# A change to a kernel

A Trainium2 kernel in raw Bass for eight cores. Each change is traced through the code before it is run; then its result is given, and at the end why.

## The inputs

From the reference program:

~~~python
kernel_name = 'mk_xattn_seq_d2_seqx_r8_2a8e5c'
~~~

The reference program's inputs, by name, type and shape, before any split over the cores:

~~~text
x: float32 [128, 64, 128]
ctx_768: float32 [128, 64, 96]
mask_BxS2_if1: int32 [128, 64]
L0_xattn_wq1: float32 [1024, 128]
L0_xattn_wk1: float32 [1024, 128]
L0_xattn_wv1: float32 [1024, 128]
L0_xattn_wo1: float32 [128, 1024]
L0_xattn_bo1: float32 [128]
L0_xattn_wq2: float32 [1024, 128]
L0_xattn_wk2: float32 [1024, 96]
L0_xattn_wv2: float32 [1024, 96]
L0_xattn_wo2: float32 [128, 1024]
L0_xattn_bo2: float32 [128]
L0_xattn_w_geglu: float32 [1024, 128]
L0_xattn_b_geglu: float32 [1024]
L0_xattn_w_ffout: float32 [128, 512]
L0_xattn_b_ffout: float32 [128]
L0_xattn_ln1_g: float32 [128]
L0_xattn_ln1_b: float32 [128]
L0_xattn_ln2_g: float32 [128]
L0_xattn_ln2_b: float32 [128]
L0_xattn_ln3_g: float32 [128]
L0_xattn_ln3_b: float32 [128]
L1_xattn_Wq: float32 [128, 1024]
L1_xattn_Wk: float32 [96, 1024]
L1_xattn_Wv: float32 [96, 1024]
L1_xattn_Wo: float32 [1024, 128]
L1_xattn_gamma: float32 [128]
L1_xattn_beta: float32 [128]
~~~

## The kernel

This version passes the check below. Parts that the changes do not touch are left out, as marked.

~~~python
from contextlib import ExitStack
import numpy as np
import concourse.bass as bass
from concourse import mybir
from concourse.alu_op_type import AluOpType as ALU
F32 = mybir.dt.float32
F32R = mybir.dt.float32r
I32 = mybir.dt.int32
ACT = mybir.ActivationFunctionType
AX_X = mybir.AxisListType.X
NCORES = 8
P = 128
ALL_NB, SEQ, D = 128, 64, 128
NB = ALL_NB // NCORES
CD = 96
BPG = 4
TOK = BPG * SEQ
TPG = TOK // P
NG = NB // BPG
ROWS = NB * SEQ
TILES = ROWS // P
FF = 4 * D
FC = FF // P
EPS = 1e-5
MASKED = -1e30
WARM_UP = 10
FIRST_FILL = 4
MASK_STEPS = 7
HALF = 512
class Attn:
    def __init__(self, name, first, heads, kw, ctx, scale):
        self.name, self.first, self.heads, self.kw, self.ctx, self.scale = name, first, heads, kw, ctx, scale
        self.narrow = heads == 16
        self.fills = ([0, 1, 2, 3], [4, 5, 6, 7]) if self.narrow else ([0, 1], [2, 3])
        self.wide = heads * SEQ
SELF = Attn("self", 0, 16, D, False, 64 ** -0.5)
CROSS = Attn("cross", NG, 16, CD, True, 64 ** -0.5)
LAST = Attn("last", 2 * NG, 8, CD, True, 128 ** -0.5)
STEPS = range(-2, LAST.first + NG + 2)
NARROW_UNITS = 2 * LAST.first
UNITS = 2 * (LAST.first + NG)
def attn(v):
    for a in (SELF, CROSS, LAST):
        if a.first <= v < a.first + NG:
            return a
    return None
def group(v):
    return v - attn(v).first
def unit_attn(u):
    return attn(u // 2) if 0 <= u < UNITS else None
def narrow(u):
    return 0 <= u < NARROW_UNITS
def scored(v, s):
    if s % 2 or not attn(v):
        return []
    if not attn(v + 1):
        return [2 * v, 2 * v + 1] if s == 0 else []
    return [2 * v + s // 2]
def scores_total(u):
    return 4 * min(u + 1, NARROW_UNITS) + 2 * max(u + 1 - NARROW_UNITS, 0)
def pv_total(u):
    return 4 * (u + 1)
FFN_NORM, END_NORM = 2 * NG, 3 * NG
LAST_STEP = LAST.first + NG - 1
def joined(v):
    return LAST_STEP - 1 <= v <= LAST_STEP
def norm_slots(m):
    if m < FFN_NORM:
        return (m - 2, 0), (m - 2, 1 if m < 2 else 2)
    ready = m - FFN_NORM + CROSS.first + 1 if m < END_NORM else m - END_NORM + LAST.first + 1
    if m < END_NORM:
        return (ready, 3), (ready + 1, 0)
    return ((ready, 3), (ready + 1, 1)) if ready < LAST_STEP else ((ready, 1), (ready + 1, 3))
NORMS = range(END_NORM + NG - 1)
TAIL_NORMS = range(END_NORM + NG - 1, END_NORM + NG + 1)
FFN_NORMS = range(FFN_NORM, END_NORM)
STATS_AT = {norm_slots(m)[0]: m for m in NORMS}
ROWS_AT = {norm_slots(m)[1]: m for m in NORMS}
ONES_AT = {(LAST.first - 1, 2): 0, (LAST.first, 2): 1}
BIAS_AT = {(0, 0): 0, (0, 1): 1} | {(m - 2, 3): m for m in range(2, FFN_NORM)} | {(m - 2, 2): m for m in range(FFN_NORM, END_NORM)}
def norm_group(m):
    return NG - 1 if m in TAIL_NORMS else m % NG
def norm_tiles(m):
    return range(m - TAIL_NORMS[0], m - TAIL_NORMS[0] + 1) if m in TAIL_NORMS else range(TPG)
def stat_set(m):
    return 0 if m < END_NORM else 1 + norm_group(m)
def stats_total(m):
    return sum(len(norm_tiles(k)) + 1 for k in range(m)) + len(norm_tiles(m))
FOLDS = {(4, 0): [("fold_qk", 0), ("fold_qk", 1)], (5, 0): [("fold_last", 0), ("fold_last", 1)]}
def ffn_group(v):
    f = v - CROSS.first - 2
    return f if 0 <= f < NG else None
def fills(v, p):
    return [("query", v + 1, k) for k in attn(v + 1).fills[p]] if attn(v + 1) else []
def turns(u):
    return [("turn", u, h) for h in range(2 if narrow(u) else 1)] if unit_attn(u) else []
def late(v):
    return attn(v + 1) is LAST or attn(v) is LAST
def turned(v, s):
    u = 2 * v + s // 2
    return [u - 1] + ([u] if (v, s) == (LAST_STEP, 2) else []) if u < UNITS else []
def projected(v, p):
    return v - 1 if p == 1 and SELF.first <= v - 1 < LAST.first else None
def value_uses(u):
    return [("value", u, h) for h in range(2)] if unit_attn(u) else []
def first_half(v, s):
    p, u, f = s // 2, 2 * v + s // 2, ffn_group(v)
    turn = [use for w in turned(v, s) for use in turns(w)] if projected(v, p) is None else []
    uses = [("gate", f, 0), ("gate", f, 1)] if p == 1 and f is not None else []
    if (v, s) == (LAST_STEP, 2):
        return [("value", u, 0), *turns(u - 1), ("value", u, 1), *turns(u)]
    if late(v):
        if p == 0 and attn(v + 1) is LAST:
            uses.append(("head", v + 1))
        return uses + (value_uses(u) if p == 1 else []) + turn
    return uses + fills(v, p)[0:2] + turn + FOLDS.get((v, s), [])
def second_half(v, s):
    p, u, f = s // 2, 2 * v + s // 2, ffn_group(v)
    q, val, ffn = fills(v, p), value_uses(u), []
    if f is not None:
        ffn = [("up", f, 0), ("up", f, 1)] if p == 1 else [("ffn_head", f)]
    if late(v):
        uses = q[0:1] + ffn + q[1:2] if p == 1 else val + q + ffn
    elif p == 1:
        uses = q[2:3] + val[0:1] + ffn + q[3:4] + val[1:2]
    else:
        uses = q[2:3] + val[0:1] + q[3:4] + val[1:2] + ffn
    if p == 1 and attn(v + 2) in (SELF, CROSS):
        uses.append(("head", v + 2))
    w = projected(v, p)
    if w is not None:
        uses = [("proj", w), *(use for t in turned(v, s - 1) for use in turns(t)), *uses, ("back", w)]
    if p == 1 and f is not None:
        uses.append(("down", f))
    return uses
NORMED = {}
SPLIT_USES = ("head", "ffn_head", "fold_qk", "fold_last")
BANKS = 4
RING = {}
HIGHS = {}
# ... lines 141 to 148 left out
SELF_SPLITS, QK_SPLITS = 6, 4
COLS, BIAS_COL = 16, 8
SPLITS = {(0, 1): ("wo1", 0), (0, 2): ("wo1", 1), (0, 3): ("ctx", 0), (1, 0): ("ctx", 1), (1, 1): ("q", 0), (1, 2): ("k", 0), (1, 3): ("q", 1), (2, 0): ("k", 1),
          (2, 1): ("v", 0), (2, 3): ("v", 1), (3, 1): ("wg", 0), (3, 2): ("wg", 1),
          (4, 1): ("wo2", 0), (4, 3): ("wo2", 1)}
SPLIT_AT = {job: n for n, job in enumerate(SPLITS.values())}
PART = {"q": 0, "k": 8, "v": 16}
def on_act(use):
    if use[0] == "query":
        if attn(use[1]) is LAST:
            return use[2] == 0 or use[2] == 2 and ffn_group(use[1] - 1) is None
        return use[2] % 2 == 0 or use[1] > 0 or use[2] == 7
    if use[0] == "turn":
        return not narrow(use[1]) or use[2] == 0
    return use[0] == "value"
def matmul3(pe, out, w, v):
    (w_hi, w_lo), (v_hi, v_lo) = w, v
    pe.matmul(out, w_lo, v_hi, start=True, stop=False)
    pe.matmul(out, w_hi, v_lo, start=False, stop=False)
    return pe.matmul(out, w_hi, v_hi, start=False, stop=True)
def wait(eng, sem, value):
    if value > 0:
        eng.wait_ge(sem, value)
VECS = ("L1_xattn_gamma", "L1_xattn_beta", "L0_xattn_bo1", "L0_xattn_bo2", "L0_xattn_b_ffout")
NORM_COLS = ("ln1_g", "ln1_b", "ln2_g", "ln2_b", "ln3_g", "ln3_b")
def build(nc, t, out):
    with ExitStack() as stack:
        def sb(name, shape, dt=F32):
            return stack.enter_context(nc.sbuf_tensor(name, shape, dt))
        def sem(name):
            return stack.enter_context(nc.semaphore(name))
        def hi_lo(name, shape):
            return [sb(f"{name}_{n}", shape, F32R) for n in ("hi", "lo")]
        ps_s = stack.enter_context(nc.psum_tensor("ps_s", [P, 2 * HALF], F32))
        ps_o = stack.enter_context(nc.psum_tensor("ps_o", [P, 2 * HALF], F32))
        ps_ring = [stack.enter_context(nc.psum_tensor(f"ps_ring{i}", [P, HALF], F32)) for i in range(BANKS)]
# ... lines 185 to 193 left out
        xrow = sb("xrow", [P, 2, TPG, D])
# ... lines 195 to 224 left out
        first = sb("raw_a", [P, COLS + 24 * P])
        raw_a, raw_b = first[:, COLS:COLS + 24 * P], sb("raw_b", [P, 24 * P])
        norm_cols, cols = first[:, 0:len(NORM_COLS)], first[:, BIAS_COL:BIAS_COL + 2 * FC]
        def views(buf, *parts):
            found, at = [], 0
            for rows, k, n in parts:
                found.append(buf[0:rows, at:at + k * n].rearrange("p (k n) -> p k n", k=k))
                at += k * n
            return found
# ... lines 234 to 236 left out
        wo_last, wg_raw = views(raw_b, (P, 8, P), (P, 8, P))
        def normed(use):
            if use[0] == "ffn_head":
                return FFN_NORM + use[1]
            return None if attn(use[1]) is LAST else use[1]
        def scale_shift(m):
            at = 2 * (m // NG)
            return norm_cols[:, at:at + 1], norm_cols[:, at + 1:at + 2]
        def out_bias(m):
            return vecs[:, 2 + m // NG, :]
        x_first, x_second, x_rest = sem("x_first"), sem("x_second"), sem("x_rest")
        vecs_loaded, mask_loaded, ctx_loaded = sem("vecs_loaded"), sem("mask_loaded"), sem("ctx_loaded")
        scaled = sem("scaled")
# ... lines 250 to 257 left out
        ring_done, ring_high = sem("ring_done"), sem("ring_high")
# ... lines 259 to 264 left out
        centred, rows_ready, first_row, biased = sem("centred"), sem("rows_ready"), sem("first_row"), sem("biased")
        def ring_bank(use):
            return ps_ring[RING[use] % BANKS]
        def ring_release(use):
            return ring_free[RING[use] % BANKS]
        def ring_filled(eng, use):
            eng.wait_ge(ring_done, RING[use] + 1)
        def ring_empty(eng, use):
            wait(eng, ring_release(use), RING[use] // BANKS)
        def ring_read(eng, uses):
            for bank in range(BANKS):
                found = [RING[u] // BANKS for u in uses if RING[u] % BANKS == bank]
                if found:
                    eng.wait_ge(ring_free[bank], max(found) + 1)
        def last_bank(u):
            return ps_s if u == UNITS - 1 else ps_o
        def odd_total(g, tiles):
            return 2 * (g + 1 - (NG - 1) + tiles[0])
        def tokens(v, batch, n):
            return slice(group(v) * TOK + batch * SEQ, group(v) * TOK + (batch + n) * SEQ)
        def rows_of(g):
            return x[:, g * TPG:(g + 1) * TPG, :]
        def flat(rows):
            return rows.rearrange("p t d -> p (t d)")
        def split_job(job):
            name, c = job
            if name == "ctx":
                part = slice(512 * c, 512 * c + 512)
                return kt[0:CD, part], ct[0][0:CD, part], ct[1][0:CD, part]
            if name == "wg":
                return (w[:, 4 * c:4 * c + 4, :] for w in (wg_raw, *wg_t))
            if name in ("wo1", "wo2"):
                return (w[:, 4 * c:4 * c + 4, :] for w in (wo_raw, *wo_t["self" if name == "wo1" else "cross"]))
            at, rows = PART[name] + 4 * c, P if name == "q" else CD
            return (w[0:rows, at:at + 4, :] for w in (raw_cross, *w_split["cross"]))
        def self_split(n):
            return (w[:, 4 * n:4 * n + 4, :] for w in (raw_self, *w_split["self"]))
        def fold_parts(use):
            kind, c = use
            bank = ring_bank(use)
            if kind == "fold_qk":
                ps = bank[:, 0:4 * CD].rearrange("p (k r) -> p k r", k=4)
                mm = [(ps[:, k, :], wq_last[:, 4 * c + k, :], wk_last[:, 4 * c + k, :]) for k in range(4)]
                return ps, mm, [w[:, 4 * c:4 * c + 4, :] for w in fold_qk]
            ps = bank[0:CD, :].rearrange("p (k r) -> p k r", k=4)
            mm = [(ps[:, k, :], wv_last[:, 4 * c + k, :], wo_last[:, 4 * c + k, :]) for k in range(4)]
            return ps, mm, [w[0:CD, 4 * c:4 * c + 4, :] for w in fold_vo]
        def head_parts(use):
            ps = ring_bank(use)[:, 0:TOK]
            if use[0] == "ffn_head":
                return ps, [f[:, :] for f in fxt]
            return ps, [f[:, use[1] % 2, :] for f in xt]
        def ot_parts(u, e):
            at = u % 2 * P + e * SEQ
            return *(o[:, :, at:at + SEQ] for o in ot), ps_o[:, e * HALF:(e + 1) * HALF].rearrange("p (j q) -> p j q", j=8)
        LAST_FOLDS = [(n, c) for n in ("fold_qk", "fold_last") for c in range(2)]
        block = stack.enter_context(nc.Block())
        @block.sync
        def _(sp):
            xr = t["x"].rearrange("b s d -> (b s) d").rearrange("(t p) d -> p t d", p=P)
            orows = out.rearrange("b s d -> (b s) d").rearrange("(t p) d -> p t d", p=P)
            def chunks(name, c=0, n=8):
                return t[name].rearrange("p (k n) -> p k n", k=8)[:, c:c + n, :]
            sp.dma_start(rows_of(0), xr[:, 0:TPG, :]).then_inc(x_first, 16)
            for n in range(QK_SPLITS):
                at = slice(COLS + 4 * n * P if n else 0, COLS + (4 * n + 4) * P)
                sp.dma_start(first[:, at], t["wqk1"][:, at]).then_inc(self_loaded[n], 16)
            sp.wait_ge(self_loaded[QK_SPLITS - 2], 16)
            sp.dma_start(rows_of(1), xr[:, TPG:2 * TPG, :]).then_inc(x_second, 16)
            sp.wait_ge(self_loaded[QK_SPLITS - 1], 16)
            sp.dma_start(raw_self[:, 16:24, :], chunks("wv1")).then_inc(self_loaded[QK_SPLITS], 16)
            sp.dma_start(x[:, 2 * TPG:TILES, :], xr[:, 2 * TPG:TILES, :]).then_inc(x_rest, 16)
            sp.dma_start(flat(vecs[:]), t["vecs"]).then_inc(vecs_loaded, 16)
            sp.dma_start(wo_raw[:, :, :], chunks("wo1")).then_inc(wo_loaded, 16)
            sp.wait_ge(scores_done, scores_total(0))
            sp.dma_start(kt[0:CD, :], t["ctx"]).then_inc(ctx_loaded, 16)
            for name, at, rows in (("wq2", 0, P), ("wk2", 8, CD), ("wv2", 16, CD)):
                sp.dma_start(raw_cross[0:rows, at:at + 8, :], chunks(name)).then_inc(cross_loaded, 16)
            sp.wait_ge(scores_done, scores_total(2))
            sp.wait_ge(split_low, SPLIT_AT[("wo1", 1)] + 1)
            sp.dma_start(wo_raw[:, :, :], chunks("wo2")).then_inc(wo_loaded, 16)
            for e in range(2):
                sp.dma_start(mask_h[64 * e:64 * e + 64, :, :],
                             t["mask"].rearrange("(t e) s -> e t s", e=2)[e:e + 1].to_broadcast([64, TILES, SEQ]))\
                    .then_inc(mask_loaded, 16)
            sp.dma_start(mask_i, t["mask"].rearrange("(a b) s -> a (b s)", a=1)).then_inc(mask_loaded, 16)
            sp.dma_start(wf_t[:, :, :], t["w_ffout"].rearrange("p (k n) -> p k n", k=FC)).then_inc(ffn_loaded, 16)
            sp.wait_ge(scores_done, scores_total(4))
            sp.wait_ge(self_low, QK_SPLITS)
            sp.wait_ge(values_low, SELF_SPLITS - QK_SPLITS)
            for dst, name in ((wq_last, "wq3"), (wk_last, "wk3"), (wv_last, "wv3")):
                sp.dma_start(dst, chunks(name)).then_inc(last_loaded, 16)
            sp.wait_ge(split_low, SPLIT_AT[("v", 1)] + 1)
            for dst, name in ((wg_raw, "w_geglu"), (wo_last, "wo3")):
                sp.dma_start(dst, chunks(name)).then_inc(last_loaded, 16)
            for m in (*NORMS[END_NORM:], *TAIL_NORMS):
                g, tiles = norm_group(m), norm_tiles(m)
                sp.wait_ge(rows_ready, m + 1)
                sp.dma_start(orows[:, g * TPG + tiles[0]:g * TPG + tiles[-1] + 1, :], orow[:, g, tiles[0]:tiles[-1] + 1, :])\
                    .then_inc(out_sent, 16)
            sp.wait_ge(out_sent, 16 * (NG + 1))
        @block.tensor
        def _(pe):
            pe.wait_ge(ident_ready, 2)
            for _ in range(WARM_UP):
                pe.matmul(ps_o[:, 0:P], ident[:, :], ident[:, :], start=True, stop=True)
            def head(use):
                ring_empty(pe, use)
                if use[0] == "ffn_head":
                    m = FFN_NORM + use[1]
                elif attn(use[1]) is LAST:
                    ring_read(pe, [("down", group(use[1]))])
                    m = None
# ... lines 378 to 381 left out
                for k in range(TPG):
                    if m is not None and (m > 0 or k > 0):
                        pe.wait_ge(rows_ready, m + 1)
                    src = xrow[:, m % 2, k, :] if m is not None else x[:, group(use[1]) * TPG + k, :]
                    last = pe.transpose(ring_bank(use)[:, k * P:(k + 1) * P], src, ident[:, :])
                last.then_inc(ring_done, 1)
            def fold(use):
                pe.wait_ge(last_loaded, 16 * 5)
                ring_empty(pe, use)
                for o, w, v in fold_parts(use)[1]:
                    last = pe.matmul(o, w, v, start=True, stop=True)
                last.then_inc(ring_done, 1)
            def gate_or_up(use):
                kind, f, i = use
                if kind == "gate":
                    ring_read(pe, [("ffn_head", f)])
                    if f == 0:
                        pe.wait_ge(split_low, SPLIT_AT[("wg", 1)] + 1)
                ring_empty(pe, use)
                for j in range(2):
                    c = 2 * i + j + (FC if kind == "gate" else 0)
                    last = matmul3(pe, ring_bank(use)[:, j * TOK:(j + 1) * TOK], [w[:, c, :] for w in wg_t],
                                   [f_[:, :] for f_ in fxt])
                last.then_inc(ring_done, 1)
            def down(use):
                f = use[1]
                if f == 0:
                    pe.wait_ge(ffn_loaded, 16)
                ring_read(pe, [("up", f, 0), ("up", f, 1)])
                ring_empty(pe, use)
                for k in range(TPG):
                    for c in range(FC):
                        last = pe.matmul(ring_bank(use)[:, k * D:(k + 1) * D], hidden[:, c, k * P:(k + 1) * P],
                                         wf_t[:, c, :], start=(c == 0), stop=(c == FC - 1))
                last.then_inc(ring_done, 1)
            def queries(use):
                _, v, k = use
                a = attn(v)
                ring_empty(pe, use)
                if k == 0:
                    ring_read(pe, [("head", v)])
                if v == SELF.first and k % 2 == 0:
                    pe.wait_ge(self_low, k // 2 + 1)
                if v == CROSS.first and k == 0:
                    pe.wait_ge(split_low, SPLIT_AT[("k", 1)] + 1)
                if v == LAST.first and k == 0:
                    ring_read(pe, LAST_FOLDS)
                rows = [f[:, v % 2, :] for f in xt]
                keys = [f[0:CD, tokens(v, 0, BPG)] for f in ct] if a.ctx else rows
                for j in range(2):
                    if a.narrow:
                        of, width = (keys, a.kw) if j else (rows, P)
                        w, tall = [w[0:width, 2 * k + j if a is SELF else 8 * j + k, :] for w in w_split[a.name]], P
                    else:
                        of, w, tall = rows, [w[:, 2 * k + j, :] for w in fold_qk], a.kw
                    last = matmul3(pe, ring_bank(use)[0:tall, j * TOK:(j + 1) * TOK], w, of)
                last.then_inc(ring_done, 1)
            def scores(u):
                v, p = divmod(u, 2)
                a, par = attn(v), v % 2
                if p == 0:
                    ring_read(pe, [k for b in range(2) for k in fills(v - 1, b)])
                if narrow(u):
                    wait(pe, shifted, u)
                    for m in range(4):
                        for e in range(2):
                            for c in range(2):
                                for r in range(2):
                                    part, at = slice(64 * r, 64 * r + 64), (2 * p + e) * SEQ
                                    mm = pe.matmul(ps_s[64 * c:64 * c + 64, r * HALF + (2 * m + e) * SEQ:r * HALF + (2 * m + e + 1) * SEQ],
                                                   qk[part, par, 2 * m + c, at:at + SEQ],
                                                   qk[part, par, 2 * m + c, TOK + at:TOK + at + SEQ], start=True, stop=True)
                                    if (m, e) == (3, 1):
                                        mm.then_inc(scores_done, 1)
# ... lines 456 to 468 left out
            def turn(use):
                _, u, h = use
                pe.wait_ge(prob_ready, u + 1)
                ring_empty(pe, use)
                for m in range(4):
                    at = h * HALF + m * P
                    last = pe.transpose(ring_bank(use)[:, m * P:(m + 1) * P], prob[:, u % 2, at:at + P], ident[:, :])
                last.then_inc(ring_done, 1)
            def values(use):
# ... lines 478 to 489 left out
                w = [w[0:a.kw, PART["v"] + 4 * h:PART["v"] + 4 * h + 4, :] for w in w_split[a.name]] if a.narrow else \
                    [w[0:a.kw, 4 * h:4 * h + 4, :] for w in fold_vo]
                matmul3(pe, ring_bank(use)[:, :], keys, [x_.rearrange("e k d -> e (k d)") for x_ in w]).then_inc(ring_done, 1)
            def heads_out(u):
                v, p = divmod(u, 2)
# ... lines 495 to 527 left out
            def project(use):
                v = use[1]
                wo = wo_t[attn(v).name]
                if v in (SELF.first, CROSS.first):
                    pe.wait_ge(split_low, SPLIT_AT[("wo1" if v == SELF.first else "wo2", 1)] + 1)
                pe.wait_ge(ot_low, 2 * (2 * v + 2))
                ring_empty(pe, use)
# ... lines 535 to 540 left out
            def turn_back(use):
                ring_read(pe, [("proj", use[1])])
                ring_empty(pe, use)
                for k in range(TPG):
                    last = pe.transpose(ring_bank(use)[:, k * P:(k + 1) * P], projt[:, k * P:(k + 1) * P], ident[:, :])
                last.then_inc(ring_done, 1)
            for v in STEPS:
                f = ffn_group(v)
                for s in range(4):
# ... lines 550 to 616 left out
                    if ffn:
                        down(("down", f))
        def queries_out(eng, copy, use):
            _, v, k = use
            a, par = attn(v), v % 2
            ring_filled(eng, use)
            if a.narrow:
                copy(qk[:, par, k, :], ring_bank(use)[:, :]).then_inc(ring_release(use), 1)
            else:
                copy(yt[0:a.kw, par, :, 2 * k * SEQ:(2 * k + 2) * SEQ].rearrange("p b (h i) -> p b h i", h=2),
                     ring_bank(use)[0:a.kw, :].rearrange("p (h b i) -> p b h i", h=2, b=BPG)).then_inc(ring_release(use), 1)
        def turn_out(eng, copy, use):
            _, u, h = use
            ring_filled(eng, use)
            if u >= 2:
                eng.wait_ge(pv_done, pv_total(u - 2))
            copy(pt[:, u % 2, h * HALF:(h + 1) * HALF], ring_bank(use)[:, :]).then_inc(ring_release(use), 1)
        def values_out(eng, copy, use):
            _, u, h = use
            ring_filled(eng, use)
            if u >= 2:
                eng.wait_ge(pv_done, pv_total(u - 2))
            copy(vt[:, u % 2, h * HALF:(h + 1) * HALF], ring_bank(use)[:, :]).then_inc(ring_release(use), 1)
        @block.scalar
        def _(act):
            def copy(dst, src):
                return act.activation(dst, src, ACT.Copy)
            def high(use):
                ps, (hi, _) = head_parts(use) if "head" in use[0] else fold_parts(use)[::2]
                if use in NORMED:
                    act.wait_ge(scaled, NORMED[use] + 1)
                else:
                    ring_filled(act, use)
                copy(hi, ps).then_inc(ring_high, 1)
            def gates(use):
                _, f, i = use
                ring_filled(act, use)
                if i == 0 and f > 0:
                    ring_read(act, [("up", f - 1, 0), ("up", f - 1, 1)])
                for j in range(2):
                    c = 2 * i + j
                    ins = act.activation(gate_t[:, c, :], ring_bank(use)[:, j * TOK:(j + 1) * TOK], ACT.Gelu,
                                         bias=cols[:, FC + c:FC + c + 1])
                ins.then_inc(ring_release(use), 1)
            def split_self(n):
                act.wait_ge(self_loaded[min(n, QK_SPLITS)], 16)
                raw, hi, _ = self_split(n)
                copy(hi, raw).then_inc(self_high, 1)
            def exps(u):
                a = unit_attn(u)
                act.wait_ge(shifted, u + 1)
                p = prob[:, u % 2, 0:a.wide]
                act.activation(p, p, ACT.Exp, scale=a.scale).then_inc(exp_done, 1)
            def heads_copied(u):
                act.wait_ge(pv_done, pv_total(u))
                if u % 2 == 0 and u > 0:
                    ring_filled(act, ("proj", u // 2 - 1))
                for e in range(2):
                    o, _, ps = ot_parts(u, e)
                    copy(o, ps).then_inc(ot_high, 1)
            def projection_out(use):
                ring_filled(act, use)
                if use[1] > 0:
                    ring_filled(act, ("back", use[1] - 1))
                copy(projt[:, :], ring_bank(use)[:, 0:TOK]).then_inc(ring_release(use), 1)
            def odd_heads(v, tiles):
                g, n, at = group(v), len(tiles), tiles[0] * D
                act.wait_ge(pv_done, pv_total(2 * v + tiles[-1]))
                for e in range(2):
                    copy(flat(orow[64 * e:64 * e + 64, g, tiles[0]:tiles[0] + n, :]),
                         last_bank(2 * v + tiles[-1] if n < TPG else 2 * v)[64:128, e * HALF + at:e * HALF + at + n * D]).then_inc(odd_copied, 1)
            split_self(0)
            for v in STEPS:
                f = ffn_group(v)
                for s in range(4):
# ... lines 692 to 695 left out
                    for use in second_half(v, s) if s % 2 else first_half(v, s):
# ... lines 697 to 708 left out
                        if use == ("value", u, 0) and gated and s == 3:
                            exps(u)
                    if not gated:
                        for w in scored(v, s):
                            exps(w)
# ... lines 714 to 718 left out
                    if (v, s) == (-2, 3):
                        split_self(1)
                        split_self(2)
                        split_self(3)
                    if (v, s) == (-1, 3):
                        split_self(4)
                        split_self(5)
                    if (v, s) in SPLITS:
                        job = SPLITS[(v, s)]
                        loaded, total = {"ctx": (ctx_loaded, 1), "wg": (last_loaded, 5), "wo1": (wo_loaded, 1),
                                         "wo2": (wo_loaded, 2)}.get(job[0], (cross_loaded, 3))
                        act.wait_ge(loaded, 16 * total)
                        if job == ("wg", 0):
                            ring_filled(act, ("query", CROSS.first - 1, 7))
                        if job == ("wo2", 0):
                            ring_filled(act, ("value", 2 * CROSS.first - 1, 1))
                        raw, hi, _ = split_job(job)
                        copy(hi, raw).then_inc(split_high, 1)
        @block.vector
        def _(dve):
            def copy(dst, src):
                return dve.tensor_copy(dst, src)
            def low(use):
                ps, (hi, lo) = head_parts(use) if "head" in use[0] else fold_parts(use)[::2]
                m = normed(use) if "head" in use[0] else None
                if m is None:
                    dve.wait_ge(ring_high, HIGHS[use] + 1)
                    dve.tensor_tensor(lo, ps, hi, ALU.subtract).then_inc(ring_release(use), 1)
                    return
                if m == 0:
                    dve.wait_ge(self_loaded[0], 16)
                ring_filled(dve, use)
                scale, shift = scale_shift(m)
                dve.tensor_scalar(ps, ps, scale, shift, ALU.mult, ALU.add).then_inc(scaled, 1)
                if m == 0:
                    split_self(0)
                dve.wait_ge(ring_high, HIGHS[use] + 1)
                dve.tensor_tensor(lo, ps, hi, ALU.subtract).then_inc(ring_release(use), 1)
            def norm_stats(m):
                rows = rows_of(norm_group(m)) if m < END_NORM else orow[:, norm_group(m), :, :]
                if m == 0:
                    dve.wait_ge(x_first, 16)
                elif m == 1:
                    dve.wait_ge(x_second, 16)
                elif m == 2:
                    dve.wait_ge(x_rest, 16)
                elif m >= END_NORM:
                    dve.wait_ge(resid_done, m - END_NORM + 1)
                elif m >= NG:
                    ring_read(dve, [("back", m - NG)])
                for k in norm_tiles(m):
                    dve.bn_stats(stats[:, k, :], rows[:, k, :]).then_inc(stat, 1)
                dve.wait_ge(stat, stats_total(m))
                dve.memset(carrier[:], 0.0).then_inc(stat, 1)
                for k in norm_tiles(m):
                    ins = dve.bn_aggr(moments[:, stat_set(m), k, :], stats[:, k, :])
                ins.then_inc(var_ready, 1)
            def norm_rows(m):
                src, dst = rows_of(norm_group(m)), xrow[:, m % 2, :, :]
                if m >= 2:
                    ring_filled(dve, ("head", m - 2) if m - 2 < FFN_NORM else ("ffn_head", m - 2 - FFN_NORM))
                dve.wait_ge(var_ready, m + 1)
                dve.wait_ge(rstd_ready, m + 1)
                for k in range(TPG):
                    ins = dve.tensor_scalar(dst[:, k, :], src[:, k, :], moments[:, 0, k, 0:1], rstd[:, 0, k:k + 1],
                                            ALU.subtract, ALU.mult)
                    if m == 0 and k == 0:
                        ins.then_inc(first_row, 1)
                ins.then_inc(rows_ready, 1)
            def centre(m):
                rows = orow[:, norm_group(m), :, :]
                dve.wait_ge(var_ready, m + 1)
                for k in norm_tiles(m):
                    ins = dve.scalar_tensor_tensor(out=rows[:, k, :], in0=rows[:, k, :], scalar=moments[:, stat_set(m), k, 0:1], in1=vecs[:, 0, :],
                                                   op0=ALU.subtract, op1=ALU.mult)
                ins.then_inc(centred, 1)
            def scale_out(m):
                rows = orow[:, norm_group(m), :, :]
                dve.wait_ge(centred, m - END_NORM + 1)
                dve.wait_ge(rstd_ready, m + 1)
                for k in norm_tiles(m):
                    ins = dve.scalar_tensor_tensor(out=rows[:, k, :], in0=rows[:, k, :], scalar=rstd[:, stat_set(m), k:k + 1], in1=vecs[:, 1, :],
                                                   op0=ALU.mult, op1=ALU.add)
                ins.then_inc(rows_ready, 1)
            def heads_low(u):
                for e in range(2):
                    hi, lo, ps = ot_parts(u, e)
                    dve.wait_ge(ot_high, 2 * u + e + 1)
                    dve.tensor_tensor(lo, ps, hi, ALU.subtract).then_inc(ot_low, 1)
            def residual(use):
                v = use[1]
                ring_filled(dve, use)
                dve.wait_ge(biased, v + 1)
                xs = flat(rows_of(group(v)))
                dve.tensor_tensor(xs, ring_bank(use)[:, 0:TOK], xs, ALU.add).then_inc(ring_release(use), 1)
            def last_residual(v, tiles):
                g, n = group(v), len(tiles)
                dve.wait_ge(pv_done, pv_total(2 * v + tiles[-1]))
                ring_read(dve, [("down", g)])
                at = tiles[0] * D
                bank = last_bank(2 * v + tiles[-1] if n < TPG else 2 * v)
                if joined(v):
                    for e in range(2):
                        dst = flat(orow[64 * e:64 * e + 64, g, tiles[0]:tiles[0] + n, :])
                        dve.wait_ge(odd_copied, odd_total(g, tiles) + e + 1)
                        ins = dve.tensor_tensor(dst, bank[0:64, e * HALF + at:e * HALF + at + n * D], dst, ALU.add)
                    ins.then_inc(resid_done, 1)
                    return
                for c in range(2):
                    for e in range(2):
                        rows = slice(64 * e, 64 * e + 64)
                        dst = flat(orow[rows, g, tiles[0]:tiles[0] + n, :])
                        ins = dve.tensor_tensor(dst, bank[64 * c:64 * c + 64, e * HALF + at:e * HALF + at + n * D],
                                                dst if c else flat(x[rows, g * TPG + tiles[0]:g * TPG + tiles[0] + n, :]), ALU.add)
                        if c == 0:
                            ins.then_inc(half_added, 1)
                    if c == 0:
                        dve.wait_ge(half_added, 2 * (g + 1))
                ins.then_inc(resid_done, 1)
            def products(use):
                _, f, i = use
                ring_read(dve, [("gate", f, i)])
                ring_filled(dve, use)
                if i == 0 and f > 0:
                    ring_filled(dve, ("down", f - 1))
                for j in range(2):
                    c = 2 * i + j
                    ins = dve.scalar_tensor_tensor(out=hidden[:, c, :], in0=ring_bank(use)[:, j * TOK:(j + 1) * TOK],
                                                   scalar=cols[:, c:c + 1], in1=gate_t[:, c, :], op0=ALU.add, op1=ALU.mult)
                ins.then_inc(ring_release(use), 1)
            def add_down(use):
                f = use[1]
                ring_filled(dve, use)
                dve.wait_ge(biased, FFN_NORM + f + 1)
                xs = flat(rows_of(f))
                dve.tensor_tensor(xs, ring_bank(use)[:, 0:TOK], xs, ALU.add).then_inc(ring_release(use), 1)
            def split_self(n):
                raw, hi, lo = self_split(n)
                dve.wait_ge(self_high, n + 1)
                dve.tensor_tensor(lo, raw, hi, ALU.subtract).then_inc(self_low, 1)
            def mask_rows():
                dve.wait_ge(mask_loaded, 48)
                dve.wait_ge(ctx_loaded, 16)
                dve.tensor_scalar(kt[CD:CD + 1, :], mask_i, 0.0, MASKED, ALU.is_equal, ALU.mult).then_inc(mask_step, 1)
                dve.tensor_scalar(has_key[:], mask_h, 0.0, None, ALU.not_equal).then_inc(mask_step, 1)
                dve.wait_ge(mask_step, 2)
                dve.tensor_reduce(any_key[:], has_key[:], AX_X, ALU.max).then_inc(mask_step, 1)
                dve.wait_ge(mask_step, 3)
                dve.tensor_scalar(last_eps[:], any_key[:], 0.0, -3e38, ALU.is_equal, ALU.mult).then_inc(mask_step, 1)
                dve.wait_ge(mask_step, 4)
                dve.tensor_scalar(row_eps[:], last_eps[:], 10.0, None, ALU.mult).then_inc(mask_step, 1)
                dve.wait_ge(mask_step, 5)
                dve.tensor_tensor(last_eps[:], row_eps[:], row_eps[:], ALU.subtract).then_inc(mask_step, 1)
                dve.wait_ge(mask_step, 6)
                dve.tensor_scalar(row_eps[:], last_eps[:], EPS, None, ALU.add).then_inc(mask_step, 1)
            def heads_of(u, buf):
                a = unit_attn(u)
                return buf[:, u % 2, 0:a.wide].rearrange("p (q j) -> p q j", j=SEQ), smax[:, u % 2, 0:a.heads], ssum[:, u % 2, 0:a.heads]
            def shift(u, between=()):
                a = unit_attn(u)
                p, top, _ = heads_of(u, prob)
                ps = ps_s[:, :] if a.narrow else ps_s[:, u % 2 * HALF:(u % 2 + 1) * HALF]
                ps = ps.rearrange("p (q j) -> p q j", j=SEQ)
                dve.wait_ge(scores_done, scores_total(u))
                dve.tensor_reduce(top, ps, AX_X, ALU.max).then_inc(max_done, 1)
                for use in between:
                    low(use)
                dve.wait_ge(max_done, u + 1)
                if u >= 2:
                    ring_filled(dve, turns(u - 2)[-1])
                dve.tensor_tensor(p, ps, top.unsqueeze(2).to_broadcast([P, a.heads, SEQ]), ALU.subtract).then_inc(shifted, 1)
            def sums(u):
                p, _, total = heads_of(u, prob)
                dve.wait_ge(exp_done, u + 1)
                dve.tensor_reduce(total, p, AX_X, ALU.add).then_inc(sum_done, 1)
                dve.wait_ge(sum_done, u + 1)
                dve.reciprocal(total, total).then_inc(recip_done, 1)
            dve.memset(mhalf[:], -0.5).then_inc(const_ready, 1)
            dve.memset(eps[:], EPS).then_inc(const_ready, 1)
            for v in STEPS:
                f = ffn_group(v)
                for s in range(4):
                    stats_of, rows_for = STATS_AT.get((v, s)), ROWS_AT.get((v, s))
                    if s % 2 == 0:
                        done = 2 * v + s // 2 - 2
                        if narrow(done) and s == 2:
                            heads_low(done)
                        heads = [use for use in first_half(v, s) if use[0] == "head"]
                        for w in scored(v, s):
                            shift(w, heads)
                        for use in first_half(v, s):
                            if use[0] == "query" and not on_act(use):
                                queries_out(dve, copy, use)
                            elif use[0] == "turn" and not on_act(use):
                                turn_out(dve, copy, use)
                            elif use[0] in ("fold_qk", "fold_last"):
                                low(use)
                        if rows_for in FFN_NORMS:
                            norm_rows(rows_for)
                        if narrow(done) and s == 0:
                            heads_low(done)
                        if s == 2 and attn(v - 1) is LAST and v < LAST_STEP:
                            last_residual(v - 1, range(TPG))
                        if (v, s) == (LAST_STEP + 1, 2):
                            for m in TAIL_NORMS:
                                last_residual(v - 1, norm_tiles(m))
                                norm_stats(m)
                    else:
                        ffn = s == 3 and f is not None
                        if not ffn:
                            for w in scored(v, s - 1):
                                sums(w)
                        if (v, s) == (LAST_STEP, 1):
                            last_residual(v - 1, range(TPG))
                        for use in second_half(v, s):
                            if use[0] == "query" and not on_act(use):
                                queries_out(dve, copy, use)
                            elif use[0] == "turn" and not on_act(use):
                                turn_out(dve, copy, use)
                            elif use[0] in ("head", "ffn_head"):
                                low(use)
                            elif use[0] == "up":
                                products(use)
                        if ffn:
                            for w in scored(v, s - 1):
                                sums(w)
                        for use in second_half(v, s):
                            if use[0] == "back":
                                residual(use)
                        if stats_of in FFN_NORMS:
                            norm_stats(stats_of)
                        if ffn:
                            add_down(("down", f))
                    if stats_of is not None and stats_of not in FFN_NORMS:
                        norm_stats(stats_of)
                    if rows_for is not None and rows_for < FFN_NORM:
                        norm_rows(rows_for)
                    if rows_for is not None and rows_for >= END_NORM:
                        scale_out(rows_for)
                    if stats_of is not None and stats_of >= END_NORM:
                        centre(stats_of)
                    if (v, s) == (LAST_STEP + 1, 3):
                        for m in TAIL_NORMS:
                            centre(m)
                            scale_out(m)
                    if (v, s) == (-2, 3):
                        split_self(1)
                        split_self(2)
                        split_self(3)
                    if (v, s) == (3, 0):
                        mask_rows()
        @block.gpsimd
        def _(pool):
            pool.memset(ident[:], 0.0).then_inc(ident_ready, 1)
            pool.wait_ge(ident_ready, 1)
            pool.affine_select(out=ident[:], in_=ident[:], compare_op=ALU.not_equal, fill=1.0, base=0,
                               pattern=[[-1, P]], channel_multiplier=1).then_inc(ident_ready, 1)
            pool.wait_ge(const_ready, 2)
            def root(m):
                pool.wait_ge(var_ready, m + 1)
                if m == END_NORM:
                    pool.wait_ge(mask_step, MASK_STEPS)
                g, cut = norm_group(m), slice(norm_tiles(m)[0], norm_tiles(m)[-1] + 1)
                e = eps[:, cut] if m < END_NORM else row_eps[:, g * TPG + cut.start:g * TPG + cut.stop]
                pool.tensor_tensor(varp[:, stat_set(m), cut], moments[:, stat_set(m), cut, 1], e, ALU.add).then_inc(scaled_ready, 1)
                pool.wait_ge(scaled_ready, m + 1)
                pool.tensor_tensor(rstd[:, stat_set(m), cut], varp[:, stat_set(m), cut], mhalf[:, cut], ALU.pow).then_inc(rstd_ready, 1)
            def add_bias(m):
                if m == 0:
                    pool.wait_ge(vecs_loaded, 16)
                pool.wait_ge(rows_ready, m + 1)
                xs = rows_of(norm_group(m))
                pool.tensor_tensor(xs, xs, out_bias(m).unsqueeze(1).to_broadcast([P, TPG, D]), ALU.add).then_inc(biased, 1)
            def weigh(u):
                a = unit_attn(u)
                pool.wait_ge(recip_done, u + 1)
                p = prob[:, u % 2, 0:a.wide].rearrange("p (q j) -> p q j", j=SEQ)
                pool.tensor_tensor(p, p, ssum[:, u % 2, 0:a.heads].unsqueeze(2).to_broadcast([P, a.heads, SEQ]),
                                   ALU.mult).then_inc(prob_ready, 1)
            def split_values(h):
                raw, hi, lo = self_split(QK_SPLITS + h)
                pool.wait_ge(self_high, QK_SPLITS + h + 1)
                pool.tensor_tensor(lo, raw, hi, ALU.subtract).then_inc(values_low, 1)
            for v in STEPS:
                for s in range(4):
                    if (v, s) == (-1, 3):
                        split_values(0)
                        split_values(1)
                    if s % 2:
                        for w in scored(v, s - 1):
                            weigh(w)
                    if (v, s) in STATS_AT:
                        root(STATS_AT[(v, s)])
                    if (v, s) == (LAST_STEP + 1, 2):
                        for m in TAIL_NORMS:
                            root(m)
                    if (v, s) in BIAS_AT:
                        add_bias(BIAS_AT[(v, s)])
                    if (v, s) in SPLITS:
                        raw, hi, lo = split_job(SPLITS[(v, s)])
                        pool.wait_ge(split_high, SPLIT_AT[SPLITS[(v, s)]] + 1)
                        pool.tensor_tensor(lo, raw, hi, ALU.subtract).then_inc(split_low, 1)
                    if (v, s) in ONES_AT:
                        k = ONES_AT[(v, s)]
                        pool.wait_ge(scores_done, scores_total(2 * (LAST.first - 2 + k) + 1))
                        pool.wait_ge(biased, v + 3)
                        pool.memset(yt[CD:CD + 1, k, :, 0:LAST.heads * SEQ], 1.0).then_inc(ones_ready, 1)
                        pool.wait_ge(ones_ready, k + 1)
def kernel(**inputs):
    import concourse.bacc as bacc
    from concourse.bass_utils import run_bass_kernel_spmd
    def whole(name):
        return np.asarray(inputs[name])
    def rows_in_chunks(w):
        return w.reshape(-1, P, w.shape[1]).transpose(1, 0, 2).reshape(P, -1)
# ... lines 1034 to 1052 left out
    handles = {k[3:]: nc.dram_tensor(k, a.shape, mybir.dt.from_np(a.dtype), kind="ExternalInput").ap() for k, a in maps[0].items()}
    out = nc.dram_tensor("out_rows", (NB, SEQ, D), F32, kind="ExternalOutput").ap()
# ... lines 1055 to 1058 left out
~~~

## The check

Each version is built for the chip and then run in the instruction-level simulator with its race detector on. The run must end, and the outputs must be finite and agree with the reference within bounds. A version can fail by a data race, a semaphore race, a deadlock, NaN or inf, wrong values, a read of memory that it has not written, or a refusal by the build. The simulator fills memory that was never written with NaN and refuses most reads of bytes that still belong to an earlier tile. The race detector takes semaphore waits and drains, with what follows from them, as order. Queue order serves between TensorE's matmuls and transposes, except in the row-tile case below; on another engine it does not order a compute instruction's write after an earlier compute instruction's read, whatever the distance. It also counts as data races, when nothing orders them, two engines on one PSUM bank and 32-partition quadrant, reads included; two matmuls from different row tiles of one tiling mode into one bank and quadrant; and two Pool instructions in which different Q7 cores both read or both write the same 16 partitions, the cores being counted from each operand's start partition. A wait on an engine's compute instruction covers its earlier compute instructions. Most reads of SBUF or PSUM bytes last written under another tensor's name are refused, padding included.

## Change 1, to the kernel above

~~~diff
--- before.py
+++ after.py
@@ -350,7 +350,7 @@
             sp.dma_start(mask_i, t["mask"].rearrange("(a b) s -> a (b s)", a=1)).then_inc(mask_loaded, 16)
             sp.dma_start(wf_t[:, :, :], t["w_ffout"].rearrange("p (k n) -> p k n", k=FC)).then_inc(ffn_loaded, 16)
             sp.wait_ge(scores_done, scores_total(4))
-            sp.wait_ge(self_low, QK_SPLITS)
+            sp.wait_ge(self_low, QK_SPLITS + 1)
             sp.wait_ge(values_low, SELF_SPLITS - QK_SPLITS)
             for dst, name in ((wq_last, "wq3"), (wk_last, "wk3"), (wv_last, "wv3")):
                 sp.dma_start(dst, chunks(name)).then_inc(last_loaded, 16)
@@ -420,8 +420,8 @@
                 ring_empty(pe, use)
                 if k == 0:
                     ring_read(pe, [("head", v)])
-                if v == SELF.first and k % 2 == 0:
-                    pe.wait_ge(self_low, k // 2 + 1)
+                if v == SELF.first and (k < 2 or k % 2 == 0):
+                    pe.wait_ge(self_low, k + 1 if k < 2 else k // 2 + 2)
                 if v == CROSS.first and k == 0:
                     pe.wait_ge(split_low, SPLIT_AT[("k", 1)] + 1)
                 if v == LAST.first and k == 0:
@@ -643,11 +643,12 @@
                 return act.activation(dst, src, ACT.Copy)
             def high(use):
                 ps, (hi, _) = head_parts(use) if "head" in use[0] else fold_parts(use)[::2]
+                ring_filled(act, use)
                 if use in NORMED:
-                    act.wait_ge(scaled, NORMED[use] + 1)
+                    scale, shift = scale_shift(normed(use))
+                    act.activation(hi, ps, ACT.Identity, bias=shift, scale=scale).then_inc(ring_high, 1)
                 else:
-                    ring_filled(act, use)
-                copy(hi, ps).then_inc(ring_high, 1)
+                    copy(hi, ps).then_inc(ring_high, 1)
             def gates(use):
                 _, f, i = use
                 ring_filled(act, use)
@@ -745,15 +746,12 @@
                     dve.wait_ge(ring_high, HIGHS[use] + 1)
                     dve.tensor_tensor(lo, ps, hi, ALU.subtract).then_inc(ring_release(use), 1)
                     return
-                if m == 0:
-                    dve.wait_ge(self_loaded[0], 16)
-                ring_filled(dve, use)
+                dve.wait_ge(ring_high, HIGHS[use] + 1)
                 scale, shift = scale_shift(m)
-                dve.tensor_scalar(ps, ps, scale, shift, ALU.mult, ALU.add).then_inc(scaled, 1)
-                if m == 0:
-                    split_self(0)
-                dve.wait_ge(ring_high, HIGHS[use] + 1)
-                dve.tensor_tensor(lo, ps, hi, ALU.subtract).then_inc(ring_release(use), 1)
+                left = flat(xrow[:, m % 2, :, :])
+                dve.scalar_tensor_tensor(out=left, in0=ps, scalar=scale, in1=hi, op0=ALU.mult, op1=ALU.subtract).then_inc(scaled, 1)
+                dve.wait_ge(scaled, NORMED[use] + 1)
+                dve.tensor_scalar(lo, left, shift, None, ALU.add).then_inc(ring_release(use), 1)
             def norm_stats(m):
                 rows = rows_of(norm_group(m)) if m < END_NORM else orow[:, norm_group(m), :, :]
                 if m == 0:
@@ -778,6 +776,8 @@
                 if m >= 2:
                     ring_filled(dve, ("head", m - 2) if m - 2 < FFN_NORM else ("ffn_head", m - 2 - FFN_NORM))
                 dve.wait_ge(var_ready, m + 1)
+                if m == 0:
+                    split_self(0, slice(0, 2))
                 dve.wait_ge(rstd_ready, m + 1)
                 for k in range(TPG):
                     ins = dve.tensor_scalar(dst[:, k, :], src[:, k, :], moments[:, 0, k, 0:1], rstd[:, 0, k:k + 1],
@@ -785,6 +785,8 @@
                     if m == 0 and k == 0:
                         ins.then_inc(first_row, 1)
                 ins.then_inc(rows_ready, 1)
+                if m == 0:
+                    split_self(0, slice(2, 4))
             def centre(m):
                 rows = orow[:, norm_group(m), :, :]
                 dve.wait_ge(var_ready, m + 1)
@@ -852,15 +854,16 @@
                 dve.wait_ge(biased, FFN_NORM + f + 1)
                 xs = flat(rows_of(f))
                 dve.tensor_tensor(xs, ring_bank(use)[:, 0:TOK], xs, ALU.add).then_inc(ring_release(use), 1)
-            def split_self(n):
-                raw, hi, lo = self_split(n)
+            def split_self(n, chunks=slice(0, 4)):
+                raw, hi, lo = (w[:, chunks, :] for w in self_split(n))
                 dve.wait_ge(self_high, n + 1)
                 dve.tensor_tensor(lo, raw, hi, ALU.subtract).then_inc(self_low, 1)
-            def mask_rows():
+            def mask_keys():
                 dve.wait_ge(mask_loaded, 48)
                 dve.wait_ge(ctx_loaded, 16)
                 dve.tensor_scalar(kt[CD:CD + 1, :], mask_i, 0.0, MASKED, ALU.is_equal, ALU.mult).then_inc(mask_step, 1)
                 dve.tensor_scalar(has_key[:], mask_h, 0.0, None, ALU.not_equal).then_inc(mask_step, 1)
+            def mask_rows():
                 dve.wait_ge(mask_step, 2)
                 dve.tensor_reduce(any_key[:], has_key[:], AX_X, ALU.max).then_inc(mask_step, 1)
                 dve.wait_ge(mask_step, 3)
@@ -925,9 +928,12 @@
                                 norm_stats(m)
                     else:
                         ffn = s == 3 and f is not None
+                        soon = [("ffn_head", f)] if s == 1 and f is not None and attn(v) is LAST else []
                         if not ffn:
                             for w in scored(v, s - 1):
                                 sums(w)
+                        for use in soon:
+                            low(use)
                         if (v, s) == (LAST_STEP, 1):
                             last_residual(v - 1, range(TPG))
                         for use in second_half(v, s):
@@ -935,7 +941,7 @@
                                 queries_out(dve, copy, use)
                             elif use[0] == "turn" and not on_act(use):
                                 turn_out(dve, copy, use)
-                            elif use[0] in ("head", "ffn_head"):
+                            elif use[0] in ("head", "ffn_head") and use not in soon:
                                 low(use)
                             elif use[0] == "up":
                                 products(use)
@@ -966,6 +972,8 @@
                         split_self(2)
                         split_self(3)
                     if (v, s) == (3, 0):
+                        mask_keys()
+                    if (v, s) == (5, 0):
                         mask_rows()
         @block.gpsimd
         def _(pool):
~~~

### Trace

**Step 1. The hunks in order.**
- SP: wait before the wq3/wk3/wv3 loads becomes `self_low >= 5`.
- `queries`: new `self_low` values for v = 0.
- ACT `high`: always waits `ring_filled`. Normed uses get `Identity` with per-partition `scale`/`shift` from `norm_cols`, written to hi. The `scaled` wait goes.
- DVE `low`: no write into the ring bank. It forms `left` in `xrow[:, m % 2]`, then lo.
- `norm_rows(0)`: two half splits around the row writes.
- `split_self(n, chunks)`: two or four chunks.
- `mask_keys` at (3,0), `mask_rows` at (5,0).
- `soon`: `ffn_head` low moved earlier at s = 1 where `attn(v) is LAST`.

**Step 2. `self_low` arithmetic.** The increments are half (chunks 0,1) → 1, half (chunks 2,3) → 2, and splits 1, 2, 3 → 3, 4, 5. `queries` for SELF reads chunks `2 * k + j`.
- k=0 reads 0,1 and waits 1; k=1 reads 2,3 and waits 2.
- k=2 reads 4,5 and waits 3; k=4 reads 8,9 and waits 4; k=6 reads 12,13 and waits 5.
- k=3, 5, 7 read the second half of a split already waited for.

SP waits 5 = QK_SPLITS + 1, so DVE's last read of the raw buffer precedes the reload. The counts agree.

**Step 3. Does DVE block in `norm_rows(0)`?** At (-2,1) it waits `self_high >= 1`. ACT's first instruction group is `split_self(0)`, which needs only `self_loaded[0]`, loaded by SP without any DVE condition. The second half follows `rows_ready`, so PE's head 0 can proceed. Splits 1 to 3 wait `self_high` 2 to 4, which ACT gives at (-2,3) after `high(("head", 0))`. That high needs PE's head 0, which needs rows already issued. No cycle.

**Step 4. Are the columns loaded for their readers?** `norm_cols = first[:, 0:6]` arrives with n = 0 (`slice(0, COLS + 4 * P)`). ACT waits `self_loaded[0]` in `split_self(0)` before any high. DVE lost its own wait, but it waits `self_high` in `norm_rows(0)` and `ring_high` in `low`, both behind that ACT wait. Later loads into `raw_a` start at COLS, so the columns survive.

**Step 5. The ring bank between ACT and DVE.** ACT reads `ps` after `ring_filled(act, use)`, so PE is finished. DVE reads `ps` after `ring_high >= HIGHS[use] + 1`, so ACT is finished. The release rides on the final `tensor_scalar`, issued after DVE waited `scaled` for the instruction that read the bank. PE's refill waits on that release. No two engines overlap in the bank.

**Step 6. Can ACT overwrite hi while DVE still reads the old one?** The dropped `scaled` wait used to cover this. Take head 2, slot 0: the earlier reader is `low(head 0)` at (-2,3). PE's head 2 waits `rows_ready >= 3`, from `norm_rows(2)` at (0,2), later on DVE. ACT's `ring_filled` therefore carries the order. For head m in general, rows are at (m-2,2) and low(m-2) at (m-4,3). For `fxt`, which has one buffer, `ffn_head` f needs rows of 8+f, issued at (6+f,0), after low(f-1) at (5+f,1). PE's reads by gate and up of f-1 precede head f on its queue. The `rows_ready` wait in `head` closes it.

**Step 7. `left` in `xrow`, backward.** The slot was written by `norm_rows(m)` and read by PE's transposes. DVE waits `ring_high`, ACT waited `ring_done`, and PE's last transpose made that increment. Both m = 0 tiles are included, since the k = 1 tile waits `rows_ready`. Shapes are [P, 2*128] against [P, 256].

**Step 8. `left` in `xrow`, forward.** `norm_rows(m + 2)` writes the slot that the `tensor_scalar` for lo read, and DVE queue order does not order a write after a read. `ring_filled(dve, ("head", m))` is met before that read and is no help. `dve.wait_ge(var_ready, m + 3)` waits on the last `bn_aggr` of `norm_stats(m + 2)`.
- m=0: low at (-2,3), stats(2) at (0,0), rows(2) at (0,2).
- m=5: low (3,3), stats(7) (5,0), rows(7) (5,2).
- m=6: low (4,3), stats(8) (5,3), rows(8) (6,0).
- m=7: low (5,3), stats(9) (6,3), rows(9) (7,0).
- m=9: low (7,1), stats(11) (8,3), rows(11) (9,0).

In each case the awaited instruction is after the read, and a wait covers earlier ones. The slot is safe.

**Step 9. Read after write, values and operands.** `left` is read after `wait_ge(scaled, NORMED[use] + 1)`. `NORMED` is built in left-out lines, but DVE's normed order stays heads 0..7 then ffn 0..3, as before. Algebraically lo = ps·scale − hi + shift, the remainder of hi. The cancellation leaves only fp32 rounding. The scalar_tensor_tensor has one PSUM input, within the Trainium skill's "PSUM" limit. Per-partition scale and bias are legal on ACTIVATE by "ScalarE: Activation LUTs". The bank no longer holds the scaled value, and the printed lines have no other reader of it.

**Step 10. Mask split.** `mask_step` reaches 2 at (3,0) and 7 at (5,0). Pool needs 7 at m = 12, whose slot is (9,3). The key row belongs to LAST, whose scores begin at v = 8. The scores wait on it is partly left out, but either total is reached in time for LAST. Every dependent mask instruction keeps its wait.

**Step 11. `soon` at v = 8 and 9 (f = 2, 3).** DVE now waits for ACT's ffn_head high before `queries_out` of k = 1. The ring order is value, value, query 0, query 1, ffn_head. With four banks, ffn_head takes the bank of value 0, which ACT releases. Query 1's unreleased bank is not needed by it. Its rows came from (v,0). ACT's preceding items are its own. `use not in soon` prevents a second low, and head v+1 was lowered at (v,0), keeping `HIGHS` order. At LAST_STEP f is None. The printed lines show no cycle.

**Step 12. Weighing.** No race, miscount or cycle follows from the printed code. The riskiest new access is the `left` scratch in `xrow` against `norm_rows(m + 2)`, closed by `dve.wait_ge(var_ready, m + 1)` in that later call. What remains is the unseen head, scores and ring-table code. The forecast is a pass.

Verdict before the run: it passes the check (chance of passing: 88 in 100).

### Result

The version passed the check. It also gave the right result on a Trainium2 chip.

## Why change 1 passed

A near version failed with a data race:

~~~text
PsumBankConflict: PSUM bank conflict (core 0): Activation READ(ps_ring0) and the earlier DVE WRITE(ps_ring0) both use PSUM bank 4, partitions 0-31, and nothing orders them: the earlier instruction is DVE instruction #12 and engine Activation is only synchronized with DVE instructions through #10.
[cut]
~~~

From that version to this one (the hunks that bear on the fault; one other is left out):

~~~diff
--- before.py
+++ after.py
@@ -740,25 +740,17 @@
             def copy(dst, src):
                 return dve.tensor_copy(dst, src)
-            early = set()
-            def scaled_rows(use):
-                return ring_bank(use)[:, TOK:2 * TOK]
-            def scale_rows(use):
-                m = normed(use)
-                if m == 0:
-                    dve.wait_ge(self_loaded[0], 16)
-                ring_filled(dve, use)
-                scale, shift = scale_shift(m)
-                dve.tensor_scalar(scaled_rows(use), head_parts(use)[0], scale, shift, ALU.mult, ALU.add).then_inc(scaled, 1)
             def low(use):
                 ps, (hi, lo) = head_parts(use) if "head" in use[0] else fold_parts(use)[::2]
-                if use not in NORMED:
+                m = normed(use) if "head" in use[0] else None
+                if m is None:
                     dve.wait_ge(ring_high, HIGHS[use] + 1)
                     dve.tensor_tensor(lo, ps, hi, ALU.subtract).then_inc(ring_release(use), 1)
                     return
-                if use not in early:
-                    scale_rows(use)
+                dve.wait_ge(ring_high, HIGHS[use] + 1)
+                scale, shift = scale_shift(m)
+                left = flat(xrow[:, m % 2, :, :])
+                dve.scalar_tensor_tensor(out=left, in0=ps, scalar=scale, in1=hi, op0=ALU.mult, op1=ALU.subtract).then_inc(scaled, 1)
                 dve.wait_ge(scaled, NORMED[use] + 1)
-                dve.wait_ge(ring_high, HIGHS[use] + 1)
-                dve.tensor_tensor(lo, scaled_rows(use), hi, ALU.subtract).then_inc(ring_release(use), 1)
+                dve.tensor_scalar(lo, left, shift, None, ALU.add).then_inc(ring_release(use), 1)
             def norm_stats(m):
                 rows = rows_of(norm_group(m)) if m < END_NORM else orow[:, norm_group(m), :, :]
@@ -937,12 +929,10 @@
                     else:
                         ffn = s == 3 and f is not None
-                        if s == 1 and f is not None and attn(v) is LAST:
-                            scale_rows(("ffn_head", f))
-                            early.add(("ffn_head", f))
+                        soon = [("ffn_head", f)] if s == 1 and f is not None and attn(v) is LAST else []
                         if not ffn:
                             for w in scored(v, s - 1):
                                 sums(w)
-                        if ("ffn_head", f) in early and s == 1:
-                            low(("ffn_head", f))
+                        for use in soon:
+                            low(use)
                         if (v, s) == (LAST_STEP, 1):
                             last_residual(v - 1, range(TPG))
~~~

The easiest break is two engines in one ring bank. ACT's `high` now waits only for `ring_filled(act, use)` and reads `ps` itself.

In the near version DVE, also only after `ring_filled`, wrote `scaled_rows(use)`: columns `TOK:2 * TOK` of that bank. Columns do not matter. The Trainium skill's "PSUM" page forbids two engines on one bank and 32-partition quadrant, and the message applies that.

Counting DVE instructions from 1 without waits gives 2 memsets, 5 for `norm_stats(0)`, a half split (8), the row writes (9, 10), a half split (11), then the scaling, #12. PE waits for `rows_ready`, on #10, so `ring_done` brings ACT knowledge only through #10. The pair is thus likely `scale_rows(("head", 0))` against ACT's read in `high`.

Here `low` puts `dve.wait_ge(ring_high, HIGHS[use] + 1)` before its first access to the bank, and that access is a read. `left` goes to `xrow`. DVE therefore enters after ACT has finished, and PE refills only on the release after the `scaled` wait. The early `scale_rows` call for `ffn_head` had the same pattern; `soon` calls the whole `low`, wait included.

The `xrow` scratch holds because `norm_rows(m + 2)` waits for `var_ready`, incremented by a DVE instruction issued after the scratch read.

The trace in hindsight. The forecast was right. Step 5 decided it: `ring_high` orders ACT's read before DVE's access to the bank. Recounted against the code, the `self_low` values 1 to 5, the norm slots of step 8 and `mask_step` 2 then 7 all hold. Step 12 ranks the `xrow` scratch as the riskiest access, while the near version failed in the bank that step 5 had closed. Step 9's `NORMED` order and step 11's claim that `ffn_head` takes value 0's bank rest on left-out ring tables; step 10's scores wait is left out too. The pass shows no deadlock or unordered access there, and the values come out within bounds in the simulator and right on the chip.

To carry over. When an engine stops waiting for another's in-place PSUM step and reads the bank itself, check that the other engine's every access to that bank and quadrant, even in other columns, is ordered before or after that read. Then check the new scratch's next writer for a completion wait that covers the scratch's last read.
